# A change to a kernel

A Trainium2 kernel in raw Bass. Each change is traced through the code before it is run; then its result is given, and at the end why.

## The inputs

From the reference program:

~~~python
kernel_name = 'mk_recurrent_d1_jaxref_r4_3ddf59'
~~~

The reference program's inputs, by name, type and shape:

~~~text
L0_attn_hidden_states: float32 [4, 1024, 256]
L0_attn_attn_norm_w: float32 [256]
L0_attn_Wq: float32 [256, 1024]
L0_attn_Wk: float32 [256, 1024]
L0_attn_Wv: float32 [256, 1024]
L0_attn_Wo: float32 [1024, 256]
L0_attn_attn_out_norm_w: float32 [128]
L0_attn_mlp_norm_w: float32 [256]
L0_attn_Wgate: float32 [256, 1024]
L0_attn_Wup: float32 [256, 1024]
L0_attn_Wdown: float32 [1024, 256]
L0_ffn_w_gate: float32 [704, 256]
L0_ffn_w_up: float32 [704, 256]
L0_ffn_w_down: float32 [256, 704]
~~~

## The kernel

This version passes the check below. Parts that the changes do not touch are left out, as marked.

~~~python
from contextlib import ExitStack
import concourse.bass as bass
from concourse import mybir
ALU = mybir.AluOpType
ACT = mybir.ActivationFunctionType
AX_X = mybir.AxisListType.X
F32 = mybir.dt.float32
F32R = mybir.dt.float32r
U32 = mybir.dt.uint32
I32 = mybir.dt.int32
P = 128
BANK = 512
QUAD = 32
QUADS = P // QUAD
# ... lines 15 to 19 left out
HI, LO = 0, 1
# ... lines 21 to 29 left out
        self.tensor, self.at, self.width = tensor, 0, width
# ... lines 31 to 42 left out
def build(nc, x, attn_w, Wq, Wk, Wv, Wo, out_w, mlp_w, Wgate, Wup, Wdown, w_gate, w_up, w_down, out):
    batches, tokens, D = x.shape
    HD = Wq.shape[1]
    H = HD // P
    KD = D // P
# ... lines 48 to 54 left out
    CH = BANK // P
    TB = CH * P
    HALVES = tokens // TB
    BLOCKS = batches * HALVES
    STEPS = HALVES * H
# ... lines 60 to 62 left out
    WCOLS = KD * HD
# ... lines 64 to 66 left out
    x_blocks = x.rearrange("b (s c p) d -> (b s) p c d", p=P, c=CH)
# ... lines 68 to 70 left out
    kept_xq, kept_h2 = (nc.dram_tensor(name, (BLOCKS, QUADS, P, KD * CH * QUAD), F32).ap()
# ... lines 72 to 77 left out
    with ctx:
        def sb(name, shape, dt):
            return ctx.enter_context(nc.sbuf_tensor(name, shape, dt))
        def sem(name):
            return ctx.enter_context(nc.semaphore(name))
# ... lines 83 to 90 left out
        wq, wk, wv = (r[:, :].rearrange(proj, a=2, k=KD) for r in (r_q, r_k, r_v))
        wo = r_o[:, :].rearrange("p (a h n) -> p a h n", a=2, h=H)
# ... lines 93 to 109 left out
        nw_out = sb("nw_out", [P, 1], F32)
        eps = sb("eps", [P, 1], F32)
        warm = sb("warm", [P, 1], F32)
        WORK = 17500
        work = sb("work", [P, WORK], F32)
        one = Arena(work, WORK)
        x_in = one.cut(CH, D)
# ... lines 117 to 122 left out
        kT = one.cut(TB)
        not_yet = one.at
        k_tok = one.cut(CH, P)
        attn = one.cut(CH, P)
        oT = one.cut(CH, P)
        squares = one.cut(CH, P)
        squares16 = squares.rearrange("p c n -> p (c n)").bitcast(mybir.dt.bfloat16)\
            .rearrange("p (c d) -> p c d", c=CH)
        x2 = one.cut(CH, ROW)
        x2_end = one.at
        state = one.cut(CH - 1, P)
        carry = one.cut(H, P)
# ... lines 135 to 147 stand in the diff
        w4_tile = one.cut(max(PIECE4))
        w4_scale = one.cut(3, max(PIECE4) // FP4_GROUP)
# ... lines 150 to 155 stand in the diff
        def by_quads(tile, k):
            return tile.rearrange("p (c k a t) -> p k c a t", c=CH, k=KD, a=QUADS)[:, k]
# ... lines 158 to 172 left out
        two.at = v_at
        raw_gate4 = two.cut(KD, N4)
        two.at = v_at + CH * BANK
# ... lines 176 to 179 left out
        xq_in = two.cut(CH * D)
# ... lines 181 to 184 left out
        two.at = qT_at
# ... lines 186 to 191 left out
        two.at = x2_end
# ... lines 193 to 195 left out
        two.at = 0
# ... lines 197 to 204 left out
        def split_product(pe, out_ap, weight, activation, kinds, first, last, skip=False):
            for n, (wp, ap) in enumerate(PRODUCTS):
# ... lines 207 to 209 left out
                done = pe.matmul(out_ap, a, b, start=first and n == 0, stop=last and n == 2,
                                 skip_group_check=skip)
            return done
        B_Q, B_K, B_V, B_SCORE, B_STATE, B_O, B_Y = 0, 1, 2, 3, 4, 5, 6
        B_TURN = B_V
# ... lines 215 to 229 stand in the diff
        x_rounded, xq_ready, xq_stored = sem("x_rounded"), sem("xq_turned"), sem("xq_stored")
        h2_ready, h2_turned, h2_stored = sem("h2_ready"), sem("h2_turned"), sem("h2_stored")
        x_loaded, xn_ready = sem("x_loaded"), sem("xn_ready")
        first_x = [sem(f"first_x_chunk{c}_loaded") for c in range(CH)]
# ... lines 234 to 239 left out
        k_done, k_ready = sem("k_done"), sem("k_ready")
        v_done, v_ready = sem("v_done"), sem("v_ready")
# ... lines 242 to 250 left out
        y_done, x2_summed, x2_sq_ready = sem("y_done"), sem("x2_summed"), sem("x2_sq_ready")
        x2_root_ready, x2_ready, x2_stored = sem("x2_root_ready"), sem("x2_ready"), sem("x2_stored")
        attn_cleared = sem("attn_cleared")
# ... lines 254 to 266 left out
        PIECES = len(PIECE_OF)
# ... lines 268 to 271 left out
        xq_loaded, h2_loaded, xb_loaded = sem("xq_loaded"), sem("h2_loaded"), sem("xb_loaded")
# ... lines 273 to 303 left out
        with nc.Block() as block:
            @block.sync
# ... lines 306 to 316 stand in the diff
                        sp.wait_ge(k_perm_ready, 1)
                    else:
# ... lines 319 to 332 left out
                def attention_transfers(b, j, first, final):
                    t0, n0 = b * STEPS, b * HALVES
# ... lines 335 to 339 left out
                    if h == 0:
                        sp.wait_ge(gu_ready, n + 1)
                        if n:
                            sp.wait_ge(xq_stored, 16 * n)
# ... lines 344 to 354 left out
                    if h == (CH if n == BLOCKS - 1 else H - 1):
                        if n + 2 < BLOCKS:
                            sp.wait_ge(x_rounded, n + 1)
# ... lines 358 to 371 stand in the diff
                          .then_inc(h2_stored, 16)
# ... lines 373 to 378 stand in the diff
                        sp.wait_ge(xq_ready, BLOCKS)
                        sp.dma_start(raw_down4[0], kept_w4[4]).then_inc(down4_loaded, 16)
                        sp.wait_ge(h2_turned, BLOCKS)
                        sp.dma_start(raw_down4[1], kept_w4[5]).then_inc(down4_loaded, 16)
                def load_piece(m, quads):
                    i, k = PIECE_OF[m]
                    for a in quads:
                        rows = w4_tile[a * QUAD:(a + 1) * QUAD, 0:PIECE4[m]]
                        if i < 2:
                            w = (w_gate, w_up)[i].rearrange("(b p) d -> p b d", p=QUAD)
                            at = k * P + a * QUAD
# ... lines 390 to 394 left out
                        for f in range(T4 // 2):
                            at = (k * T4 // 2 + f) * P + a * QUAD
                            if at >= N4:
                                at -= REST4
                            sp.dma_start(rows[:, f], w[:, :, at:at + QUAD]).then_inc(piece_loaded, 16)
                def load_turned(to, quads, done_sem):
                    for q in range(QUADS):
# ... lines 402 to 407 stand in the diff
                    for j in range(ROLL, STEPS):
                        attention_transfers(b, j, False, False)
                    for j in range(ROLL):
                        attention_transfers(b + 1, j, False, False)
                for j in range(ROLL, STEPS):
                    attention_transfers(batches - 1, j, False, True)
                sp.wait_ge(o_done, batches * STEPS)
                sp.wait_ge(h2_stored, 16 * 2)
                load_turned(h2_in, kept_h2[0], h2_loaded)
# ... lines 417 to 434 left out
                for n in range(BLOCKS):
                    exchange4(n * CH)
                    if n == 0:
                        sp.wait_ge(wdown_ready, 2)
                        sp.dma_start(xb, x_blocks[0]).then_inc(xb_loaded, 16)
# ... lines 440 to 444 left out
                    if n == 0:
                        sp.dma_start(x2b, kept[0][:, :, 0:D]).then_inc(xb_loaded, 16)
                    else:
                        sp.wait_ge(res_ready, n)
                        sp.dma_start(out_blocks[n - 1], res).then_inc(out_stored, 16)
                        sp.dma_start(xb, x_blocks[n]).then_inc(xb_loaded, 16)
                        if n == BLOCKS - 1:
                            sp.wait_ge(x2_stored, 16 * (BLOCKS + 1))
                        sp.dma_start(x2b, kept[n][:, :, 0:D]).then_inc(xb_loaded, 16)
# ... lines 454 to 466 left out
                for i, (c0, c1) in enumerate(((0, CH - 1), (CH - 1, CH))):
                    sp.wait_ge(res_ready, BLOCKS + i)
                    sp.dma_start(out_blocks[BLOCKS - 1][:, c0:c1, :], res[:, c0:c1, :]).then_inc(out_stored, 16)
# ... lines 470 to 473 left out
            def _(pool):
# ... lines 475 to 481 left out
                pool.affine_select(out=causal[:, :, :], in_=causal[:, :, :], compare_op=ALU.is_ge, fill=0.0,
# ... lines 483 to 489 stand in the diff
                    pool.wait_ge(sum_read, n + 2)
                    for c in range(CH):
                        pool.wait_ge(g4_ready, n * CH + c + 2)
                        pool.tensor_tensor(res[:, c, :], res[:, c, :], g4[:, c, :], ALU.mult).then_inc(product_ready, 1)
# ... lines 494 to 499 left out
            def _(pe):
# ... lines 501 to 544 left out
                pe.wait_ge(w_ready, 1)
                for k in range(KD):
                    pe.wait_ge(hT_hi, k + 1)
                    for wp in (HI, LO):
                        pe.matmul(ps[:, B_K, :], wk[:, wp, k, 0:P], hT[:, 0, HI, k, :], start=k == 0 and wp == HI,
                                  stop=False)
                for k in range(KD):
                    pe.wait_ge(hT_ready, k + 1)
                    done = pe.matmul(ps[:, B_K, :], wk[:, HI, k, 0:P], hT[:, 0, LO, k, :], start=False,
                                     stop=k == KD - 1)
                done.then_inc(k_done, 1)
                pe.wait_ge(w_ready, 2)
                project(wq, B_Q, 0, 0, q_done)
# ... lines 558 to 564 stand in the diff
                        m = n * 2 * CH + 2 * c + e
                        gate_bank, up_bank = banks4(n, c, e)
                        both = ((wgate4, gate_bank, gate4_done), (wup4, up_bank, up4_done))
                        for w, bank, done_sem in [both[i] for i in networks]:
                            if w is wgate4:
                                if (c, e) == (0, 0):
                                    pe.wait_ge(xT_ready, n * TURNS + KD)
                                if m > 1:
                                    pe.wait_ge(s_gate4_ready, m)
                            elif n == 0 and c == 0:
                                if e:
                                    pe.wait_ge(o_norm_ready, batches * STEPS)
                            elif n == 0 and c == 1:
                                pe.wait_ge(h4_ready, 2)
                                pe.wait_ge(x2_summed, BLOCKS + 1)
                            else:
                                pe.wait_ge(h4_ready, m - 1)
                            for k in range(KD):
                                done = split_product(pe, ps[:, bank, 0:HALF4],
                                                     lambda a: w[:, a, k, e * HALF4:(e + 1) * HALF4],
                                                     lambda a: xqT[:, a, k, c * P:(c + 1) * P],
                                                     "activation stationary", k == 0, k == KD - 1)
                            done.then_inc(done_sem, 1)
                def score_and_project(b, j, final):
                    t0, n0 = b * STEPS, b * HALVES
# ... lines 590 to 592 left out
                    ahead = not (final and s == HALVES - 1)
                    pe.wait_ge(k_ready, t0 + j + 1)
                    pe.wait_ge(q_ready, t0 + j + 1)
# ... lines 596 to 599 left out
                    if h == CH and ahead:
# ... lines 601 to 605 left out
                    if final and last:
                        pe.wait_ge(w4_ready, 2 * KD)
# ... lines 608 to 615 stand in the diff
                def attend(b, j, first, final):
                    t0, n0 = b * STEPS, b * HALVES
                    h, s = j % H, j // H
                    ahead = not (final and s == HALVES - 1)
                    half, hv = h // CH, (h % CH) * P
                    pe.wait_ge(k_tok_ready, t0 + j + 1)
# ... lines 622 to 625 left out
                                         v_sb[:, half, c, hv:hv + P], start=True, stop=True)
                    done.then_inc(ds_done, 1)
# ... lines 628 to 633 stand in the diff
                    pe.wait_ge(attn_ready, t0 + j + 1)
                    if not first or j:
                        pe.wait_ge(o_norm_ready, t0 + j)
# ... lines 637 to 643 left out
                        done = pe.matmul(ps[:, B_O, c * P:(c + 1) * P], qT[:, j % 2, c * P:(c + 1) * P], before,
                                         start=False, stop=True, skip_group_check=True)
# ... lines 646 to 653 stand in the diff
                for j in range(ROLL):
                    score_and_project(0, j, False)
                    attend(0, j, True, False)
                score_and_project(0, ROLL, False)
                for b in range(batches - 1):
                    for j in range(ROLL, STEPS):
                        attend(b, j, False, False)
                        if j < STEPS - 1:
# ... lines 662 to 722 left out
                def last_down4():
                    for f in range(T4):
                        if f in (0, FIRST4):
                            pe.wait_ge(hq_hi, LAST4 + (1 if f == 0 else 2))
                        parts = (HI, LO) if f < FULL4 else (HI,)
                        for a in parts:
                            pe.matmul(ps[:, B_GATE, 0:D], hqT[:, HI, f, :], wdown4[:, a, f, :],
                                      start=f == 0 and a == HI, stop=False)
                    for f in range(T4):
                        if f in (0, FIRST4):
                            pe.wait_ge(hqT_ready, LAST4 + (1 if f == 0 else 2))
                        done = pe.matmul(ps[:, B_GATE, 0:D], hqT[:, LO, f, :], wdown4[:, HI if f < FULL4 else LO, f, :],
                                         start=False, stop=f == T4 - 1)
                    done.then_inc(out4_done, 1)
# ... lines 737 to 744 stand in the diff
                gate_up(0, 0)
                out_projection(H - 1, batches * STEPS)
                def networks(n, final):
                    for c in range(CH):
                        if c:
                            gate_up4(n, c)
# ... lines 751 to 770 left out
            def _(act):
                def chunks(t):
                    return t.rearrange("p (c n) -> p c n", c=CH)
                def normed_h(parity, value):
                    act.wait_ge(xn_ready, value)
# ... lines 776 to 779 left out
                def turned_hi(k, parity, value, banks=H_BANKS):
                    act.wait_ge(h_turned, value)
                    act.activation(hT[:, parity, HI, k, :], ps[:, banks[k], :], ACT.Copy,
                                   scale=nw_attn[:, k:k + 1]).then_inc(hT_hi, 1)
# ... lines 784 to 786 left out
                def copy_q(value, slot):
                    act.wait_ge(q_done, value)
                    act.activation(qT[:, slot, :], ps[:, B_Q, :], ACT.Copy).then_inc(q_ready, 1)
# ... lines 790 to 796 stand in the diff
                def copy_v(value, half, c, bank=B_V):
                    act.wait_ge(v_done, value)
                    act.activation(v_sb[:, half, c, :], ps[:, bank, :], ACT.Copy).then_inc(v_ready, 1)
                def o_hi(value):
                    act.wait_ge(oT_ready, value)
                    act.activation(onT[:, HI, :], oT.rearrange("p c n -> p (c n)"), ACT.Copy).then_inc(onT_hi, 1)
                def last_o_hi(value):
                    act.wait_ge(o_turned, value)
                    act.activation(onT[:, HI, :], ps[:, B_TURN, :], ACT.Copy).then_inc(onT_hi, 1)
                def o_root(value):
# ... lines 807 to 812 left out
                    act.activation(small[:, OR, :], small[:, OS, :], ACT.Sqrt, scale=1.0 / P, bias=eps[:, 0:1])\
                       .then_inc(o_root_ready, 1)
                    act.activation(small[:, OA, :], small[:, OS, :], ACT.Identity, scale=1.0 / P, bias=eps[:, 0:1])\
                       .then_inc(o_arg_ready, 1)
# ... lines 817 to 823 stand in the diff
                    act.wait_ge(x2_summed, value)
                    for c in range(CH):
                        done = act.activation(squares16[:, c, :], x2[:, c, 0:D], ACT.Square,
                                              accum_out=small[:, XS, c:c + 1])
                    done.then_inc(x2_sq_ready, 1)
                def x2_root(value):
                    act.wait_ge(x2_sq_ready, value)
                    act.activation(small[:, XR, :], small[:, XS, :], ACT.Sqrt, scale=1.0 / D, bias=eps[:, 0:1])\
                       .then_inc(x2_root_ready, 1)
                def normed_h2(value, to):
                    act.wait_ge(x2_ready, value)
                    if value <= BLOCKS:
                        act.wait_ge(xn_ready, min(value + 1, BLOCKS))
# ... lines 837 to 843 left out
                def xT_hi_of(n, turns):
                    for r in turns:
                        to, loaded, src, read = (xqT, xq_loaded, xq_in, (up4_done, n * 2 * CH)) if r < KD else \
                                                (h2T, h2_loaded, h2_in, (up_done, n * FT))
                        k = r % KD
                        if k == 0:
                            act.wait_ge(loaded, 16 * QUADS * (n + 1))
                            if n:
                                act.wait_ge(*read)
                            elif r == 0:
                                act.wait_ge(k_done, batches * STEPS)
                        act.activation(as_tokens(to[:, HI, k, :]), landed(src, k), ACT.Copy)\
                           .then_inc(xT_hi, 1)
                def weights4_hi(m, turned_piece):
                    act.wait_ge(piece_ready, m + 1)
                    to = halves4(m, HI)
                    if PIECE_OF[m][0] == 2:
                        turned_piece = turned_piece.rearrange("p (f n) -> p f n", n=D)
                    act.activation(to, turned_piece, ACT.Copy).then_inc(w4_hi, 1)
# ... lines 863 to 870 stand in the diff
                    act.activation(r_gate_up[:, HI, :, s, b * PIECE:(b + 1) * PIECE], gu_piece, ACT.Copy,
                                   scale=nw_mlp[:, s:s + 1])\
                       .then_inc(gu_hi, 1)
                for j, nw in enumerate((attn_w, mlp_w)):
                    act.dma_start((nw_attn, nw_mlp)[j][:, :], nw.rearrange("(k p) -> p k", p=P),
                                  allow_slow_non_contiguous=True).then_inc(s_nw, 16)
                act.dma_start(nw_out[:, :], out_w.rearrange("(p a) -> p a", a=1)).then_inc(s_nw, 16)
# ... lines 878 to 881 left out
                for c in range(DVE_CENTRES, CH):
                    done = act.activation(h_sb[:, c, :], x_in[:, c, :], ACT.Identity, bias=small[:, XS, c:c + 1])
                    done.then_inc(centred_by_act, 1)
                weight_hi(0)
                weight_hi(1)
                act.wait_ge(s_nw, 48)
# ... lines 888 to 901 stand in the diff
                    h, s = j % H, j // H
                    last = j == STEPS - 1
                    ahead = not (final and s == HALVES - 1)
                    if final and last:
                        act.wait_ge(k_turned, 1)
                        act.wait_ge(ds_done, t0 + j)
# ... lines 908 to 924 stand in the diff
                        x2_squares(n0 + s + 1)
                        x2_root(n0 + s + 1)
                    if h == CH - 1 and ahead:
# ... lines 928 to 933 left out
                    if final and j == STEPS - LAG:
                        act.wait_ge(w4_loaded, 16 * KD)
                        act.wait_ge(k_tok_ready, t0 + j + 1)
# ... lines 937 to 943 stand in the diff
                        for k in range(2):
                            weights4_hi(4 + k, raw_down4[k])
                        last_o_hi(LAG)
                    o_root(t0 + j + 1)
                    if h == 0 and ahead:
                        ln_sqrt(n0 + s + 2)
                    if h == 2 and ahead:
# ... lines 951 to 967 left out
                def hmT_hi(n, f):
                    act.wait_ge(hm_ready, n * FT + f + 1)
                    act.activation(hmT[:, f % 2, HI, :], hm, ACT.Copy).then_inc(hm_hi, 1)
# ... lines 971 to 986 left out
                def gate_out(m, bank=B_OUT4):
# ... lines 988 to 990 left out
                    act.activation(g4[:, m % CH, :], ps[:, bank, 0:D], ACT.Silu).then_inc(g4_ready, 1)
# ... lines 992 to 996 left out
                def wdown_hi_of(i):
# ... lines 998 to 1000 left out
                    act.activation(wdown[:, HI, part, :], raw_wdown[:, part, :], ACT.Copy).then_inc(wdown_hi, 1)
# ... lines 1002 to 1041 left out
            def _(dve):
# ... lines 1043 to 1053 left out
                def ln_stats(parity, n, mine):
                    if n:
                        dve.wait_ge(x_loaded, 16 * n)
# ... lines 1057 to 1069 left out
                def ln_roots(parity, n, mine):
                    dve.wait_ge(ln_root_ready, n + 1)
                    y, u = ln[:, LNY, :, :], ln[:, LNU, :, :]
                    settled(dve.reciprocal(y, ln[:, LNR, :, :]), mine)
                    settled(dve.tensor_tensor(u, y, y, ALU.mult), mine)
                    settled(dve.scalar_tensor_tensor(u, u, -0.5, ln[:, LNA, :, :], ALU.mult, ALU.mult), mine)
                    settled(dve.scalar_tensor_tensor(ln_factor[:, parity, :, :], u, 1.5, y, ALU.add, ALU.mult), mine)
                def rms_factor(parity, mine):
                    u = ln[:, LNU, 0, :]
                    settled(dve.tensor_tensor(u, ln_factor[:, parity, 0, :], ln_factor[:, parity, 1, :], ALU.mult), mine)
                    settled(dve.tensor_tensor(small[:, HR, :], u, ln[:, LNA, 0, :], ALU.mult), mine)
                def normalize(parity):
# ... lines 1082 to 1084 left out
                    done.then_inc(xn_ready, 1)
# ... lines 1086 to 1090 left out
                def o_lo(value):
                    dve.wait_ge(onT_hi, value)
                    dve.tensor_tensor(onT[:, LO, :], oT.rearrange("p c n -> p (c n)"), onT[:, HI, :].bitcast(F32),
                                      ALU.subtract).then_inc(onT_ready, 1)
# ... lines 1095 to 1098 left out
                def residual(parity, value):
                    dve.wait_ge(y_done, value)
                    dve.wait_ge(x2_stored, value * 16)
                    dve.tensor_tensor(x2[:, :, 0:D], ps[:, B_Y:B_Y + 2, :].rearrange("p a (c d) -> p (a c) d", d=D),
                                      xn[:, parity, :, :], ALU.add).then_inc(x2_summed, 1)
                def x2_factor(value, mine):
                    dve.wait_ge(x2_root_ready, value)
                    settled(dve.tensor_scalar(small[:, XA, :], small[:, XS, :], 1.0 / D, EPS, ALU.mult, ALU.add), mine)
                    inverse_root(XA, XR, x2[:, :, D], mine)
                    dve.sem_inc(x2_ready, 1)
                def weight_lo(i):
# ... lines 1110 to 1121 stand in the diff
                    dve.scalar_tensor_tensor(lo, gu_piece, nw_mlp[:, s:s + 1], hi.bitcast(F32),
                                             ALU.mult, ALU.subtract).then_inc(gu_ready, 1)
# ... lines 1124 to 1127 left out
                def fp4_max(data, scale, mine):
                    settled(dve.tensor_reduce(scale[:, 0, :], groups_of(data), AX_X, ALU.max, apply_absolute_value=True),
                            mine)
                def fp4_scales(data, to, scale, mine):
                    m, s_, r = (scale[:, i, :] for i in range(3))
# ... lines 1133 to 1149 left out
                dve.tensor_scalar(small[:, XS, :], mv[:, 0, :, 0], -1.0, None, ALU.mult).then_inc(minus_mean, 1)
# ... lines 1151 to 1169 left out
                def early_extras(b, j, mine):
                    h, s = j % H, j // H
                    n = b * HALVES + s
                    ahead, rounds_piece, final = n < BLOCKS - 1, 1 <= n <= PIECES, n == BLOCKS - 1
                    x_of_block = xn[:, s, :, :].rearrange("p c d -> p (c d)")
                    if rounds_piece:
                        piece, scale, grid_w = w4_of(n - 1)
# ... lines 1177 to 1189 stand in the diff
                        dve.transpose(h_flat[:, 0:PIECE4[n - 1]].rearrange("p (b t) -> p b t", t=QUAD),
                                      piece.rearrange("p (b t) -> p b t", t=QUAD)).then_inc(piece_ready, 1)
# ... lines 1192 to 1214 left out
                def late_extras(b, j, mine):
                    h, s = j % H, j // H
                    n = b * HALVES + s
                    ahead, rounds_piece, final = n < BLOCKS - 1, 1 <= n <= PIECES, n == BLOCKS - 1
                    x_of_block = xn[:, s, :, :].rearrange("p c d -> p (c d)")
                    if rounds_piece:
                        piece, scale, grid_w = w4_of(n - 1)
                    if h == 0 and ahead:
                        ln_stats(1 - s, n + 1, mine)
                    if h == (0 if final else CH):
# ... lines 1225 to 1230 stand in the diff
                        fp4_add(piece, grid_w, mine)
                    if h == 2 and ahead:
                        normalize(1 - s)
                    if h == CH - 1 and ahead:
                        turned_lo(0, 1 - s, n * KD + KD + 1)
                        turned_lo(1, 1 - s, n * KD + KD + 2)
                    if h == CH - 1 and rounds_piece:
                        settled(fp4_scaled(piece, scale), mine)
# ... lines 1239 to 1249 left out
                    if h == CH + 1 and final:
                        dve.wait_ge(xq_stored, 16 * n + 16)
# ... lines 1252 to 1256 left out
                    if h == CH + 3 and n < PIECES:
                        piece, scale, grid_w = w4_of(n)
# ... lines 1259 to 1261 left out
                def weights4_lo(m, turned_piece):
                    i, k = PIECE_OF[m]
                    dve.wait_ge(w4_hi, m + 1)
                    hi, lo = halves4(m, HI), halves4(m, LO)
                    if i == 2:
                        turned_piece = turned_piece.rearrange("p (f n) -> p f n", n=D)
                    if m < PIECES - 1:
                        dve.tensor_tensor(lo, turned_piece, hi.bitcast(F32), ALU.subtract).then_inc(w4_ready, 1)
# ... lines 1270 to 1277 left out
                    dve.tensor_tensor(hi[high, last, :], turned_piece[high, last, :], hi[high, last, :].bitcast(F32),
                                      ALU.subtract).then_inc(w4_ready, 1)
                def turn_o():
                    dve.transpose(oT.rearrange("p c (a d) -> p c a d", a=QUADS), o_landed).then_inc(oT_ready, 1)
                for i in range(3, W_OUT):
                    weight_lo(i)
                dve.wait_ge(attn_cleared, 1)
                def attention(b, j, first, final, mine):
                    t0, n0 = b * STEPS, b * HALVES
                    h, s = j % H, j // H
                    n = n0 + s
                    ahead = not (final and s == HALVES - 1)
# ... lines 1290 to 1302 stand in the diff
                    elif not first or j >= LAG:
                        o_lo(t0 + j - 1)
                    dve.wait_ge(ds_done, t0 + j + 1)
# ... lines 1306 to 1319 left out
                    dve.wait_ge(o_root_ready, t0 + j + 1)
                    inverse_root(OA, OR, small[:, RO, :], mine, (o_arg_ready, t0 + j + 1))
                    factor = small[:, RO, :]
                    if final and j >= PLAIN:
                        if j == PLAIN:
                            dve.wait_ge(moved_out, 16 * (t0 + j + 2))
                        else:
                            dve.wait_ge(o_turned, j - PLAIN)
                        dve.tensor_tensor(o_plain, ps[:, B_O, :].rearrange("p (c n) -> p c n", c=CH),
                                          factor.rearrange("p (c n) -> p c n", n=1).to_broadcast([P, CH, P]),
                                          ALU.mult).then_inc(o_norm_ready, 1)
                    else:
                        dve.wait_ge(moved_out, 16 * (t0 + j + 2))
                        dve.tensor_tensor(o_perm, ps[:, B_O, :].rearrange("p (c a d) -> p c a d", c=CH, a=QUADS),
                                          factor.rearrange("p (c a d) -> p c a d", a=1, d=1)
                                          .to_broadcast([P, CH, QUADS, QUAD]), ALU.mult).then_inc(o_norm_ready, 1)
# ... lines 1336 to 1387 left out
                def mlp_product(n, f):
                    dve.wait_ge(up_done, n * FT + f + 1)
                    dve.wait_ge(s_gate_ready, n * FT + f + 1)
                    dve.tensor_tensor(hm, ps[:, B_UP, :], s_gate, ALU.mult).then_inc(hm_ready, 1)
# ... lines 1392 to 1395 left out
                def product4(n, c, e):
# ... lines 1397 to 1399 left out
                    dve.tensor_tensor(h4[:, c % 2, e * HALF4:(e + 1) * HALF4], ps[:, banks4(n, c, e)[1], 0:HALF4],
                                      s_gate4[:, e, :], ALU.mult).then_inc(h4_ready, 1)
                def hq_lo(m):
                    dve.wait_ge(hq_hi, m + 1)
                    landing, to = hq_homes(m)
                    dve.tensor_tensor(to[:, LO, :, :].rearrange("p f (a t) -> p f a t", t=QUAD), turned4_sb(landing),
                                      to[:, HI, :, :].rearrange("p f (a t) -> p f a t", t=QUAD).bitcast(F32),
                                      ALU.subtract).then_inc(hqT_ready, 1)
                def last_hq_lo():
                    for i, (bank, f0, f1) in enumerate(((B_TURN4, 0, FIRST4), (B_OUT4, FIRST4, T4))):
                        dve.wait_ge(hq_hi, LAST4 + i + 1)
                        dve.tensor_tensor(hqT[:, LO, f0:f1, :],
                                          ps[:, bank, 0:(f1 - f0) * P].rearrange("p (f n) -> p f n", n=P),
                                          hqT[:, HI, f0:f1, :].bitcast(F32), ALU.subtract).then_inc(hqT_ready, 1)
# ... lines 1414 to 1420 left out
                def wdown_lo(i):
                    dve.wait_ge(wdown_hi, i + 1)
                    part = slice(i * FT // 2, (i + 1) * FT // 2)
                    dve.tensor_tensor(wdown[:, LO, part, :], raw_wdown[:, part, :], wdown[:, HI, part, :].bitcast(F32),
                                      ALU.subtract).then_inc(wdown_ready, 1)
                DVE_BLOCK = CH * (SCALE_STEPS + ROUND_STEPS)
                def networks(n, final):
                    mine = Tally(n * DVE_BLOCK)
                    for c in range(CH):
# ... lines 1430 to 1462 left out
                        if (n, c) == (2, 0):
                            dve.wait_ge(h2_ready, BLOCKS + 1)
                            dve.wait_ge(o_turned, STEPS - PLAIN - 1)
# ... lines 1466 to 1499 left out
def kernel(**inputs):
# ... lines 1501 to 1506 left out
    for name in _INS:
        a = _np.ascontiguousarray(inputs[name])
        arrays[f"in_{name}"] = a
        args.append(nc.dram_tensor(f"in_{name}", a.shape, _mybir.dt.from_np(a.dtype), kind="ExternalInput").ap())
    shape = inputs[_INS[0]].shape
    args.append(nc.dram_tensor("out_0", shape, _mybir.dt.float32, kind="ExternalOutput").ap())
# ... lines 1513 to 1515 left out
~~~

## The check

Each version is built for the chip and then run in the instruction-level simulator with its race detector on. The run must end, and the outputs must be finite and agree with the reference within bounds. A version can fail by a data race, a semaphore race, a deadlock, NaN or inf, wrong values, a read of memory that it has not written, or a refusal by the build. The simulator fills memory that was never written with NaN and refuses most reads of bytes that still belong to an earlier tile.

## Change 1, to the kernel above

~~~diff
--- before.py
+++ after.py
@@ -135,13 +135,13 @@
         assert one.at - not_yet >= 2 * WCOLS
         v_at = CH * D
         raw_w = [work[:, at:at + WCOLS].rearrange("p (k n) -> p k n", k=KD)
-                 for at in (v_at, v_at + WCOLS, not_yet)]
-        raw_w.append(work[:, not_yet + WCOLS:not_yet + 2 * WCOLS].rearrange("p (h n) -> p h n", h=H))
+                 for at in (v_at + WCOLS, v_at, not_yet)]
         stats = one.cut(CH, 6)
         mv = one.cut(2, CH, 2)
         ln = one.cut(4, 2, CH)
         ln_factor = one.cut(2, 2, CH)
         small = one.cut(12, CH)
+        out_at = one.at
         xq_new = one.cut(CH * D)
         x_scale = one.cut(3, CH * GX)
         down4_at = one.at
@@ -150,6 +150,8 @@
         grid_x = x_in.rearrange("p c d -> p (c d)")
         h_flat = h_sb.rearrange("p c d -> p (c d)")
         assert one.at - down4_at >= N4P and max(PIECE4) <= CH * D
+        assert one.at - out_at >= WCOLS
+        raw_out = work[:, out_at:out_at + WCOLS].rearrange("p (h n) -> p h n", h=H)
         leaving = one.cut(QUADS, 2, CH * QUAD)
         arriving = r_gate4[:, 0:2 * TB].bitcast(F32).rearrange("p (a i x) -> p a i x", a=QUADS, i=2)
         gu_piece = h_flat[:, 0:2 * PIECE].rearrange("p (i n) -> p i n", i=2)
@@ -215,15 +217,15 @@
         H_BANKS, FIRST_H_BANKS = (B_K, B_SCORE), (B_STATE, B_SCORE)
         LAG, ROLL = 2, 3
         PLAIN = STEPS - LAG - 1
-        WARM = 6
+        WARM = 4
         DVE_CENTRES = 1
         FIRST_V_BANKS = (B_O, B_STATE, B_TURN, B_Y)
         s_nw = sem("norm_weights_loaded")
         FIRST = 2 * P
-        w_parts = [(1, 0, FIRST), (0, 0, FIRST), (2, 0, BANK), (1, FIRST, HD), (0, FIRST, HD), (2, BANK, HD), (3, 0, D)]
+        w_parts = [(1, 0, FIRST), (0, 0, FIRST), (2, 0, BANK), (1, FIRST, HD), (0, FIRST, HD), (2, BANK, HD)]
         W_OUT = 6
-        projections = ((Wq, wq), (Wk, wk), (Wv, wv), (Wo, wo))
-        w_loaded = [sem(f"weight_part{i}_loaded") for i in range(len(w_parts))]
+        projections = ((Wq, wq), (Wk, wk), (Wv, wv))
+        w_loaded = [sem(f"weight_part{i}_loaded") for i in range(len(w_parts) + 1)]
         w_hi, w_ready = sem("weight_hi_done"), sem("weight_ready")
         gu_loaded, gu_hi, gu_ready = sem("wgate_up_loaded"), sem("wgate_up_hi"), sem("wgate_up_ready")
         piece_loaded, piece_ready, piece_stored = sem("piece_loaded"), sem("piece_turned"), sem("piece_stored")
@@ -306,11 +308,12 @@
             def _(sp):
                 for c in range(CH):
                     sp.dma_start(x_in[:, c, :], x_blocks[0][:, c, :]).then_inc(first_x[c], 16)
-                for i, (n, c0, c1) in enumerate(w_parts):
+                def load_weight(i):
+                    n, c0, c1 = w_parts[i]
                     w = projections[n][0].rearrange("(k p) n -> p k n", p=P)
                     sp.dma_start(raw_w[n][:, :, c0:c1], w[:, :, c0:c1]).then_inc(w_loaded[i], 16)
-                sp.wait_ge(xn_ready, 1)
-                sp.dma_start(x_in, x_blocks[1]).then_inc(x_loaded, 16)
+                for i in range(W_OUT):
+                    load_weight(i)
                 def exchange(value, o=None, turned_o=None, again=True):
                     if not again:
                         sp.wait_ge(leaving_clear, 1)
@@ -358,14 +361,15 @@
                             sp.dma_start(x_in, x_blocks[n + 2]).then_inc(x_loaded, 16)
                         sp.wait_ge(xq_ready, n + 1)
                         sp.dma_start(kept_xq[n].rearrange("a p x -> p a x"), in_quads(h_flat)).then_inc(xq_stored, 16)
-                    if final and j == STEPS - CH + 1:
+                    if final and j == STEPS - CH - 1:
+                        sp.wait_ge(xq_stored, 16)
+                        sp.wait_ge(x2_summed, BLOCKS)
+                        load_turned(xq_in, kept_xq[0], xq_loaded)
+                    if final and j == STEPS - CH:
                         sp.wait_ge(piece_stored, 16 * (PIECES - 2))
                         sp.wait_ge(o_done, b * STEPS + STEPS - CH)
                         for k in range(KD):
                             sp.dma_start(raw_gate4[:, k, :], kept_w4[2 + k]).then_inc(w4_loaded, 16)
-                        sp.wait_ge(xq_stored, 16)
-                        sp.wait_ge(x2_summed, BLOCKS)
-                        load_turned(xq_in, kept_xq[0], xq_loaded)
                     if h == CH + 1:
                         sp.wait_ge(h2_turned, n + 1)
                         sp.dma_start(kept_h2[(n + BLOCKS - 1) % BLOCKS].rearrange("a p x -> p a x"), in_quads(h_flat))\
@@ -373,6 +377,8 @@
                     if h in (CH + 1, CH + 2) and n < PIECES:
                         if n:
                             sp.wait_ge(piece_ready, n)
+                        else:
+                            sp.wait_ge(w_ready, W_OUT + 2)
                         load_piece(n, range(QUADS // 2) if h == CH + 1 else range(QUADS // 2, QUADS))
                     if final and j == STEPS - LAG:
                         sp.wait_ge(piece_stored, 16 * (PIECES - 2))
@@ -402,6 +408,9 @@
                         sp.dma_start(in_quads(to)[q * QUAD:(q + 1) * QUAD],
                                      quads[q].rearrange("(b p) x -> p b x", b=QUADS)).then_inc(done_sem, 16)
                 exchange(1, again=False)
+                sp.dma_start(raw_out, Wo.rearrange("(h p) n -> p h n", p=P)).then_inc(w_loaded[W_OUT], 16)
+                sp.wait_ge(xn_ready, 1)
+                sp.dma_start(x_in, x_blocks[1]).then_inc(x_loaded, 16)
                 for j in range(ROLL):
                     attention_transfers(0, j, True, False)
                 for b in range(batches - 1):
@@ -483,7 +492,6 @@
                                    base=0, pattern=[[0, 1], [1, P]], channel_multiplier=-1).then_inc(s_const, 1)
                 pool.wait_ge(w_ready, W_OUT)
                 pool.memset(attn, 0.0).then_inc(attn_cleared, 1)
-                pool.wait_ge(w_ready, len(w_parts))
                 pool.memset(x2, 0.0).then_inc(x2_summed, 1)
                 pool.sem_inc(product_ready, 1)
                 for n in range(BLOCKS - 1):
@@ -558,7 +566,6 @@
                 pe.wait_ge(w_ready, 3)
                 for c in range(CH):
                     values(0, c, 0, FIRST_V_BANKS[c])
-                pe.wait_ge(w_ready, W_OUT)
                 pe.wait_ge(q_ready, 1)
                 def gate_up4(n, c, halves=(0, 1), networks=(0, 1)):
                     for e in halves:
@@ -608,8 +615,14 @@
                         gate_up4(0, 0, (0,), (0,))
                     else:
                         pe.wait_ge(k_perm_ready, t0 + j + 1)
+                        if (b, j) == (0, 0):
+                            pe.wait_ge(w_ready, 4)
                         project(wk, B_K, h_next, s_next, k_done)
+                        if (b, j) == (0, 0):
+                            pe.wait_ge(w_ready, 5)
                         project(wq, B_Q, h_next, s_next, q_done)
+                        if (b, j) == (0, 0):
+                            pe.wait_ge(w_ready, W_OUT)
                     pe.wait_ge(v_ready, min(CH, STEPS - j) + t0 + j if final else t0 + j + CH)
                     if ahead or h < CH:
                         values(*((1, h, s) if h < CH else (0, h - CH, 1 - s)))
@@ -628,6 +641,7 @@
                     if h == CH - 1 and ahead:
                         pe.wait_ge(h_ready, n0 + s + 1)
                         pe.wait_ge(k_perm_ready, t0 + j + 2)
+                        pe.wait_ge(k_ready, t0 + j + 2)
                         turn_h(0)
                         pe.wait_ge(attn_ready, t0 + j + 1)
                         turn_h(1)
@@ -646,8 +660,9 @@
                     done.then_inc(o_done, 1)
                     if not first or j >= LAG:
                         if (j - LAG) % H == 0:
-                            pe.wait_ge(w_ready, len(w_parts))
                             pe.wait_ge(x2_summed, n0 + s + 1)
+                        if first and j - LAG in (0, CH):
+                            pe.wait_ge(w_ready, W_OUT + 1 + (j - LAG) // CH)
                         out_projection((j - LAG) % H, t0 + j - 1)
                     if final and j > PLAIN:
                         turn_o(t0 + j)
@@ -737,8 +752,9 @@
                 pe.wait_ge(attn_ready, batches * STEPS)
                 pe.wait_ge(state_ready, batches * UPDATES)
                 gate_up4(0, 0, (0,), (1,))
+                gate_up4(0, 0, (1,), (0,))
                 out_projection(H - 2, batches * STEPS - 1)
-                gate_up4(0, 0, (1,))
+                gate_up4(0, 0, (1,), (1,))
                 turn_o(batches * STEPS)
                 pe.wait_ge(gu_ready, BLOCKS + 1)
                 pe.wait_ge(s_gate4_ready, 2)
@@ -790,7 +806,8 @@
                 def copy_k(value):
                     act.wait_ge(k_done, value)
                     act.activation(kT, ps[:, B_K, :], ACT.Copy).then_inc(k_ready, 1)
-                def permute_k():
+                def permute_k(value):
+                    act.wait_ge(k_done, value)
                     act.activation(k_perm,
                                    ps[:, B_K, :].rearrange("p (c b t) -> p c b t", b=QUADS, t=QUAD), ACT.Copy)\
                        .then_inc(k_perm_ready, 1)
@@ -817,7 +834,7 @@
                 def first_state(value, before):
                     act.wait_ge(ds_done, value)
                     if before == 0:
-                        act.wait_ge(w_ready, len(w_parts))
+                        act.wait_ge(attn_cleared, 1)
                     act.wait_ge(state_ready, before)
                     act.activation(state[:, 0, :], ps[:, B_STATE, 0:P], ACT.Copy).then_inc(state_ready, 1)
                 def x2_squares(value):
@@ -863,8 +880,11 @@
                 def weight_hi(i):
                     n, c0, c1 = w_parts[i]
                     act.wait_ge(w_loaded[i], 16)
-                    scale = nw_out[:, 0:1] if n == 3 else 1.0
-                    act.activation(projections[n][1][:, HI, :, c0:c1], raw_w[n][:, :, c0:c1], ACT.Copy, scale=scale)\
+                    act.activation(projections[n][1][:, HI, :, c0:c1], raw_w[n][:, :, c0:c1], ACT.Copy).then_inc(w_hi, 1)
+                def weight_out_hi(i):
+                    act.wait_ge(w_loaded[W_OUT], 16)
+                    heads = slice(i * CH, (i + 1) * CH)
+                    act.activation(wo[:, HI, heads, :], raw_out[:, heads, :], ACT.Copy, scale=nw_out[:, 0:1])\
                        .then_inc(w_hi, 1)
                 def wgate_up_hi(b, s):
                     act.wait_ge(gu_loaded, 32 * (b * HALVES + s) + 32)
@@ -888,14 +908,15 @@
                 turned_hi(0, 0, 1, FIRST_H_BANKS)
                 turned_hi(1, 0, 2, FIRST_H_BANKS)
                 weight_hi(2)
+                permute_k(1)
+                copy_k(1)
                 weight_hi(3)
-                copy_k(1)
-                permute_k()
-                for i in range(4, len(w_parts)):
-                    weight_hi(i)
                 copy_q(1, 0)
-                act.wait_ge(w_ready, 5)
-                for c in range(CH):
+                weight_hi(4)
+                act.wait_ge(w_ready, 4)
+                copy_v(1, 0, 0, FIRST_V_BANKS[0])
+                weight_hi(5)
+                for c in range(1, CH):
                     copy_v(c + 1, 0, c, FIRST_V_BANKS[c])
                 def attention(b, j, first, final):
                     t0, n0 = b * STEPS, b * HALVES
@@ -908,17 +929,23 @@
                         act.activation(k_tok, chunks(ps[:, B_K, :]), ACT.Copy).then_inc(k_tok_ready, 1)
                         last_o_hi(1)
                     else:
-                        copy_k(t0 + j + 2)
                         if not (final and j == STEPS - LAG):
                             act.wait_ge(moved_out, 16 * (t0 + j + 1))
-                            permute_k()
+                            permute_k(t0 + j + 2)
+                        copy_k(t0 + j + 2)
+                        if final and j == STEPS - LAG:
+                            xT_hi_of(0, range(KD))
                         if not first or j >= LAG:
                             o_hi(t0 + j - 1)
                         copy_q(t0 + j + 2, (j + 1) % 2)
                     if ahead or h < CH:
+                        if (b, j) == (0, 0):
+                            act.wait_ge(w_ready, 5)
                         copy_v(t0 + j + CH + 1, *((1, h) if h < CH else (0, h - CH)))
                     if s == 0:
                         first_state(t0 + j + 1, b * UPDATES + updates_before(j))
+                    if first and j < 2:
+                        weight_out_hi(j)
                     if h == 1:
                         wgate_up_hi(b, s)
                     if h == 2:
@@ -937,7 +964,6 @@
                         act.wait_ge(oT_ready, t0 + j - 1)
                         for k in range(KD):
                             weights4_hi(2 + k, raw_gate4[:, k, :])
-                        xT_hi_of(0, range(KD))
                     if final and last:
                         act.wait_ge(down4_loaded, 32)
                         act.wait_ge(q_done, batches * STEPS)
@@ -1110,12 +1136,12 @@
                     n, c0, c1 = w_parts[i]
                     dve.wait_ge(w_hi, i + 1)
                     hi, lo = (projections[n][1][:, part, :, c0:c1] for part in (HI, LO))
-                    if n == 3:
-                        done = dve.scalar_tensor_tensor(lo, raw_w[n][:, :, c0:c1], nw_out[:, 0:1], hi.bitcast(F32),
-                                                        ALU.mult, ALU.subtract)
-                    else:
-                        done = dve.tensor_tensor(lo, raw_w[n][:, :, c0:c1], hi.bitcast(F32), ALU.subtract)
-                    done.then_inc(w_ready, 1)
+                    dve.tensor_tensor(lo, raw_w[n][:, :, c0:c1], hi.bitcast(F32), ALU.subtract).then_inc(w_ready, 1)
+                def weight_out_lo(i):
+                    dve.wait_ge(w_hi, W_OUT + i + 1)
+                    heads = slice(i * CH, (i + 1) * CH)
+                    dve.scalar_tensor_tensor(wo[:, LO, heads, :], raw_out[:, heads, :], nw_out[:, 0:1],
+                                             wo[:, HI, heads, :].bitcast(F32), ALU.mult, ALU.subtract).then_inc(w_ready, 1)
                 def wgate_up_lo(b, s):
                     dve.wait_ge(gu_hi, b * HALVES + s + 1)
                     hi, lo = (r_gate_up[:, part, :, s, b * PIECE:(b + 1) * PIECE] for part in (HI, LO))
@@ -1177,13 +1203,8 @@
                     if h == 0 and rounds_piece:
                         dve.wait_ge(xq_ready, n)
                         fp4_grid(piece, grid_w, mine)
-                    if h == 1 and ahead:
-                        ln_roots(1 - s, n + 1, mine)
-                        rms_factor(1 - s, mine)
                     if h == 2 and n:
                         residual(1 - s, n)
-                    if h == 3:
-                        x2_factor(n + 1, mine)
                     if h == 3 and rounds_piece:
                         fp4_add(piece, grid_w, mine, ALU.subtract)
                     if h == CH and rounds_piece:
@@ -1225,6 +1246,8 @@
                         if n:
                             dve.wait_ge(xq_ready, n)
                         fp4_scales(x_of_block, xq_new, x_scale, mine)
+                    if n == 0 and h in (1, 2):
+                        weight_out_lo(h - 1)
                     if h == 1:
                         wgate_up_lo(b, s)
                     if h == 1 and rounds_piece:
@@ -1290,13 +1313,15 @@
                     dve.wait_ge(scores_done, t0 + j + 1)
                     dve.copy_predicated(attn, causal[:, :, :].bitcast(I32).to_broadcast([P, CH, P]),
                                         ps[:, B_SCORE, :].rearrange("p (c n) -> p c n", c=CH)).then_inc(attn_ready, 1)
+                    if h == 1 and ahead:
+                        ln_roots(1 - s, n + 1, mine)
+                        rms_factor(1 - s, mine)
+                    if h == 3:
+                        x2_factor(n + 1, mine)
                     if not (final and j == STEPS - 1):
                         turn_k(t0 + j + 1)
                         if not first or j >= LAG:
                             turn_o()
-                    if first and j == 0:
-                        weight_lo(W_OUT)
-                        dve.wait_ge(w_ready, len(w_parts))
                     early_extras(b, j, mine)
                     if final and j == STEPS - 1:
                         last_o_lo(t0 + j - 1)
~~~

### Trace

1. The diff, in order.
- Staging: `raw_w[0]` and `raw_w[1]` swap places. Wo's staging leaves `not_yet + WCOLS` for `raw_out`, over `xq_new`, `x_scale`, `w4_tile` and `w4_scale`.
- `WARM` goes from 6 to 4, `w_parts` has six entries, and `w_loaded` keeps seven semaphores.
- SP: the Wo load and the `x_in` load come after `exchange(1)`. The `xq_in` load moves to j = STEPS-5 and the `raw_gate4` load to STEPS-4. The first piece load waits `w_ready` 8.
- Pool: the wait on all parts before `memset(x2)` goes.
- PE: waits for 4, 5 and 6 move into the first score step. `k_ready` is added before `turn_h`. The Wo waits become 7 and 8. Gate half 1 runs before `out_projection(H - 2)`.
- ACT: `permute_k` precedes `copy_k`, the prologue is reordered, Wo is rounded in two parts, and `xT_hi_of(0, ...)` runs earlier.
- DVE: `weight_out_lo` runs in late extras. `ln_roots`, `rms_factor` and `x2_factor` run before `turn_k`.

2. Sizes. The printed definitions and the input shapes point to CH = 4, D = 256, KD = 2, H = 8, HD = 1024, WCOLS = 2048. Wo is H*D = 2048 columns, so the view fits. The new assert needs 1024 + 3*CH*GX + max(PIECE4) + 3*max(PIECE4)/FP4_GROUP >= 2048. GX, PIECE4 and FP4_GROUP are on left-out lines, so the total cannot be formed. The assert also keeps `raw_out` below `leaving`, which is cut afterwards.

3. Does a v copy overwrite unread staging? `v_at` is 1024. Wk now occupies 1024..3072 and Wq 3072..5120. `two.at = v_at + CH * BANK` shows that a v half is 2048 columns, so half 0 lies over Wk and half 1 over Wq. Wk is parts 0 and 3, and its last read is `weight_lo(3)`, which gives `w_ready` 4. ACT waits 4 before `copy_v(1, 0, 0, ...)`. Wq is parts 1 and 4, and ACT waits 5 before the first half-1 copy at (0, 0). ACT's own reads are covered too, because `weight_lo(3)` and `weight_lo(4)` wait for `w_hi` 4 and 5 before they raise `w_ready` to 4 and 5. Closed.

4. Wv at `not_yet` covers `k_tok`, `attn`, `oT` and `squares`, 512 each, exactly 2048. `x2` starts past it, so `memset(x2)` no longer needs Wo's rounding. `attn` keeps `pool.wait_ge(w_ready, W_OUT)`. `state` and `carry` lie beyond Wv too, so `first_state` waiting only for `attn_cleared` is enough.

5. Prologue on PE. The first k, q and v projections wait 1, 2 and 3. At (0, 0), head 1's k waits 4 and q waits 5. `values(1, 0, 0)` reads Wv columns from 512, which is part 5, behind wait 6. Banks B_O, B_STATE, B_V and B_Y hold the first v chunks. `v_ready` >= 0 + 0 + 4 precedes later values, and `attend` follows it. Can this cycle? On `w_ready` ACT waits only for 4 before `weight_hi(5)`, which needs `w_hi` 4, already given. DVE runs `weight_lo(3..5)` before attention. No cycle.

6. `permute_k(1)` waits `k_done` 1 itself. Both ACT copies read B_K. Does a PE write of B_K now escape `copy_k`? In the score step PE waits both `k_ready` t0+j+1 and `k_perm_ready` t0+j+1 before projecting. In `attend` at h = 3 the added `k_ready` t0+j+2 precedes `turn_h(0)`, which targets B_K. That wait is exactly what the reversal requires.

7. Wo staging. SP issues the load after `exchange(1)`, whose `k_perm_ready` 1 needs only early projections. ACT `weight_out_hi(0)` and `(1)` run at j = 0 and 1, each behind `w_loaded[W_OUT]` 16. DVE `weight_out_lo(0)` and `(1)` run in late extras at h = 1 and 2 of n = 0, waiting `w_hi` 7 and 8. The printed overwrites are later: `xq_new` by `fp4_scales` at h = 4, behind DVE's own waits on `dve1` in `settled`, and `w4_tile` by SP at h = 5 after `w_ready` 8. Both ACT reads are covered through `w_hi` 8. `nw_out` is ready because ACT waited `s_nw` 48 and DVE follows its `w_hi`.

8. Does PE wait for all of Wo? The condition is `first and j - LAG in (0, CH)`. At j = 2 `first` is True and PE waits 7, enough for heads 0 to 3. At j = 6 the call is `attend(b, j, False, False)`, so the wait for 8 is never emitted. Can `out_projection(4)` then read `wo` early? In `attend(0, 6)` PE first does `pe.wait_ge(attn_ready, t0 + j + 1)`, value 7. DVE raises it in attention 6, long after `weight_out_lo(1)` in late extras of j = 2. DVE's queue is strict FIFO, and an increment fires at completion. The kernel likewise relies on one increment on the last of several ACT writes. The HI halves come before by `w_hi` 8. The missing wait is redundant.

9. Cycle at PE j = 2: `w_ready` 7 needs DVE late extras of j = 1, which need ACT j = 0. Neither needs PE's projection at j = 2. DVE at j = 2 needs ACT j = 1. Closed.

10. Moved DVE factors. `ln_roots` at h = 1 needs `ln_root_ready` n+1 from `ln_sqrt`, issued by ACT at h = 0, fed by DVE late extras of h = 0. `x2_factor` at h = 3 needs ACT's `x2_squares` and `x2_root` at h = 2, fed by `residual` in early extras of h = 2. All producers belong to the previous step. `Tally` values follow emission order, though its body is left out.

11. Final batch on SP. With two halves (parities s and 1-s) STEPS is 16. At j = 11 the wait for `x2_summed` BLOCKS is met by the residual at h = 2, j = 10. At j = 12 the wait for `o_done` b*16+12 is met by `attend(11)`, and no values call writes v half 0 in that final half, so `raw_gate4` may land there. The `xq_in` load loses the earlier `o_done` wait on its queue. Its address depends on lines 176 to 179, left out. It cannot lie in v half 1, which the passing version still read at j = 13 to 15. The `x2_summed` wait fits the release of `xn` parity 0, and it is kept.

12. `xT_hi_of(0, ...)` now precedes `copy_q`, so only `k_done` orders the `xqT` write. If `xqT` shared bytes with `hT` or Wq, the last q projection would still be reading them. The explicit wait `k_done` batches*STEPS names Wk as the storage released, but the definition is left out. This stays a small open risk.

13. Tail on PE. Gate half 1 at m = 1 has no gate wait. Attention and state banks are released by the `attn_ready` and `state_ready` waits just above, and B_K by the last `k_tok_ready`. B_O belongs to up half 1, which keeps `o_norm_ready`. B_TURN is written by `turn_o` afterwards, so it cannot hold this gate. `out_projection` uses B_Y. No printed conflict.

14. No printed line gives a certain fault. The riskiest new access is the Wo staging over `xq_new` and `w4_tile`, closed by DVE's own `settled` waits and `sp.wait_ge(w_ready, W_OUT + 2)`. What remains is the unseen placement of `xqT` and `xq_in`. The forecast is a pass, with a data race as the main alternative.

Verdict before the run: it passes the check (chance of passing: 79 in 100).

### Result

The version passed the check. It also gave the right result on a Trainium2 chip.

## Why change 1 passed

A near version failed with a data race:

~~~text
RaceCondition: Single-core race (core 0)
WRITE(work) without proper synchronization with prior op READ(work) which is DVE instruction #31, but this WRITE is only synchronized with DVE instructions through #30.
Prior Instruction I-10778 : DVE TensorTensor wait:S[weight_hi_done]>=5 out=[dt.float32r@r_q_set+2304:[[4096, 128], [1024, 2], [1, 768]]] in=[dt.float32@work_set+1280:[[17500, 128], [1024, 2], [1, 768]], dt.float32@r_q_set+256:[[4096, 128], [1024, 2], [1, 768]]] op=AluOpType.subtract  update:S[weight_ready]++1
[cut]
~~~

From that version to this one:

~~~diff
--- before.py
+++ after.py
@@ -136,5 +136,5 @@
         v_at = CH * D
         raw_w = [work[:, at:at + WCOLS].rearrange("p (k n) -> p k n", k=KD)
-                 for at in (v_at, v_at + WCOLS, not_yet)]
+                 for at in (v_at + WCOLS, v_at, not_yet)]
         stats = one.cut(CH, 6)
         mv = one.cut(2, CH, 2)
~~~

The tightest place is the reuse of weight staging by the v copies. ACT issues `copy_v(1, 0, 0, FIRST_V_BANKS[0])` after `act.wait_ge(w_ready, 4)`, and v half 0 starts at `v_at` = 1024.

In this version `raw_w[1]` (Wk) sits there, because of `for at in (v_at + WCOLS, v_at, not_yet)`. Wk is parts 0 and 3, and the last read, `weight_lo(3)`, raises `w_ready` to 4. Wq lies at 3072, under half 1, whose first copy waits for `w_ready` 5.

In the near version Wq was at 1024. The message's reader waits `weight_hi_done` >= 5 and reads `work` at 1280 = 1024 + 256, 768 columns in each of two rows, writing `r_q_set`. That is `weight_lo(4)`, which raises `w_ready` to 5. The write is ordered only through DVE #30, likely `weight_lo(3)`. The message does not name the writer; it is likely the first `copy_v`, whose 512 columns from 1024 meet 1280.

The deciding rule is that a write over staging must be ordered after the last read of the tensor staged there, here by waiting for that read's increment. It comes from the message and the code.

Separately, the chip run of this version gave the right result. The near version on a chip: not run.

The trace in hindsight. The forecast was right. Step 3 decided it, placing Wk at 1024 to 3072 under v half 0 and pairing it with wait 4, and Wq under half 1 with wait 5. Step 10 misstates one number: `ln_roots(1 - s, n + 1, mine)` passes n + 1, so in terms of the block index n it waits for `ln_root_ready` n + 2, which is what `ln_sqrt(n0 + s + 2)` fits. Step 2 left the space sum open, and the build's success settles it. Steps 11 and 12 rested on the unprinted homes of `xq_in` and `xqT`, step 11 partly through what the passing code did. Step 13 inferred gate and up banks without the body of `banks4`, and step 10 took the `Tally` values on trust. The pass shows no fault in these on the inputs run, but does not show the addresses or banks.

To carry over. When a count on a shared semaphore is lowered or staging areas are reordered, map each new write onto the tensor staged beneath it and check that the awaited value proves that tensor's last read complete.
